# DLRM tower: per-turn schedule for table row sums, six piece slots that also hold the raw layer weights, and a new order for the last lookup turns

A Trainium2 kernel in raw Bass, reviewed for correctness before it was run.

## The reference

~~~python
import numpy as np
import jax
import jax.numpy as jnp
def _softmax(x, axis=-1):
    return jax.nn.softmax(x, axis=axis)
def _gelu(x):
    return jax.nn.gelu(x, approximate=True)
def _silu(x):
    return jax.nn.silu(x)
def _sigmoid(x):
    return jax.nn.sigmoid(x)
def _layernorm(x, axis=-1, eps=1e-05):
    m = jnp.mean(x, axis=axis, keepdims=True)
    v = jnp.var(x, axis=axis, keepdims=True)
    return (x - m) / jnp.sqrt(v + eps)
def _scatter_add(tgt, idx, src, axis=0):
    return tgt.at[idx].add(src)
def _segment_sum(src, seg, n):
    return jax.ops.segment_sum(src, seg, n)
kernel_name = 'mk_dlrm_tower_d1_rec_r8_eb1186'
def setup_inputs(seed: int=0):
    np.random.seed(seed)
    _w = jnp.asarray
    def _rec_inputs():
        import jax
        import jax.numpy as jnp
        _tk = jax.random.key(seed)
        dense_ctx = jax.random.normal(jax.random.fold_in(_tk, 190), (2048, 16), jnp.float32)
        ids = jnp.stack([jax.random.randint(jax.random.fold_in(_tk, 200 + f), (2048,), 0, v, jnp.int32) for f, v in enumerate([1000, 1000, 12500, 1250, 12500, 125000, 125000, 12500, 12500, 1000, 125000, 1250, 1250, 1000, 1250, 1250, 1000, 1000, 1250, 1000, 1250, 12500, 12500, 1000, 1000, 1250, 1000, 1250, 1000, 12500, 1250, 1250, 1000, 1000, 1250, 1000, 1000, 1250, 1250])], axis=1)
        tbl_0 = 0.05 * jax.random.normal(jax.random.fold_in(_tk, 500 + 0), (1000, 64), jnp.float32)
        tbl_1 = 0.05 * jax.random.normal(jax.random.fold_in(_tk, 500 + 1), (1000, 64), jnp.float32)
        tbl_2 = 0.05 * jax.random.normal(jax.random.fold_in(_tk, 500 + 2), (12500, 64), jnp.float32)
        tbl_3 = 0.05 * jax.random.normal(jax.random.fold_in(_tk, 500 + 3), (1250, 64), jnp.float32)
        tbl_4 = 0.05 * jax.random.normal(jax.random.fold_in(_tk, 500 + 4), (12500, 64), jnp.float32)
        tbl_5 = 0.05 * jax.random.normal(jax.random.fold_in(_tk, 500 + 5), (125000, 64), jnp.float32)
        tbl_6 = 0.05 * jax.random.normal(jax.random.fold_in(_tk, 500 + 6), (125000, 64), jnp.float32)
        tbl_7 = 0.05 * jax.random.normal(jax.random.fold_in(_tk, 500 + 7), (12500, 64), jnp.float32)
        tbl_8 = 0.05 * jax.random.normal(jax.random.fold_in(_tk, 500 + 8), (12500, 64), jnp.float32)
        tbl_9 = 0.05 * jax.random.normal(jax.random.fold_in(_tk, 500 + 9), (1000, 64), jnp.float32)
        tbl_10 = 0.05 * jax.random.normal(jax.random.fold_in(_tk, 500 + 10), (125000, 64), jnp.float32)
        tbl_11 = 0.05 * jax.random.normal(jax.random.fold_in(_tk, 500 + 11), (1250, 64), jnp.float32)
        tbl_12 = 0.05 * jax.random.normal(jax.random.fold_in(_tk, 500 + 12), (1250, 64), jnp.float32)
        tbl_13 = 0.05 * jax.random.normal(jax.random.fold_in(_tk, 500 + 13), (1000, 64), jnp.float32)
        tbl_14 = 0.05 * jax.random.normal(jax.random.fold_in(_tk, 500 + 14), (1250, 64), jnp.float32)
        tbl_15 = 0.05 * jax.random.normal(jax.random.fold_in(_tk, 500 + 15), (1250, 64), jnp.float32)
        tbl_16 = 0.05 * jax.random.normal(jax.random.fold_in(_tk, 500 + 16), (1000, 64), jnp.float32)
        tbl_17 = 0.05 * jax.random.normal(jax.random.fold_in(_tk, 500 + 17), (1000, 64), jnp.float32)
        tbl_18 = 0.05 * jax.random.normal(jax.random.fold_in(_tk, 500 + 18), (1250, 64), jnp.float32)
        tbl_19 = 0.05 * jax.random.normal(jax.random.fold_in(_tk, 500 + 19), (1000, 64), jnp.float32)
        tbl_20 = 0.05 * jax.random.normal(jax.random.fold_in(_tk, 500 + 20), (1250, 64), jnp.float32)
        tbl_21 = 0.05 * jax.random.normal(jax.random.fold_in(_tk, 500 + 21), (12500, 64), jnp.float32)
        tbl_22 = 0.05 * jax.random.normal(jax.random.fold_in(_tk, 500 + 22), (12500, 64), jnp.float32)
        tbl_23 = 0.05 * jax.random.normal(jax.random.fold_in(_tk, 500 + 23), (1000, 64), jnp.float32)
        tbl_24 = 0.05 * jax.random.normal(jax.random.fold_in(_tk, 500 + 24), (1000, 64), jnp.float32)
        tbl_25 = 0.05 * jax.random.normal(jax.random.fold_in(_tk, 500 + 25), (1250, 64), jnp.float32)
        tbl_26 = 0.05 * jax.random.normal(jax.random.fold_in(_tk, 500 + 26), (1000, 64), jnp.float32)
        tbl_27 = 0.05 * jax.random.normal(jax.random.fold_in(_tk, 500 + 27), (1250, 64), jnp.float32)
        tbl_28 = 0.05 * jax.random.normal(jax.random.fold_in(_tk, 500 + 28), (1000, 64), jnp.float32)
        tbl_29 = 0.05 * jax.random.normal(jax.random.fold_in(_tk, 500 + 29), (12500, 64), jnp.float32)
        tbl_30 = 0.05 * jax.random.normal(jax.random.fold_in(_tk, 500 + 30), (1250, 64), jnp.float32)
        tbl_31 = 0.05 * jax.random.normal(jax.random.fold_in(_tk, 500 + 31), (1250, 64), jnp.float32)
        tbl_32 = 0.05 * jax.random.normal(jax.random.fold_in(_tk, 500 + 32), (1000, 64), jnp.float32)
        tbl_33 = 0.05 * jax.random.normal(jax.random.fold_in(_tk, 500 + 33), (1000, 64), jnp.float32)
        tbl_34 = 0.05 * jax.random.normal(jax.random.fold_in(_tk, 500 + 34), (1250, 64), jnp.float32)
        tbl_35 = 0.05 * jax.random.normal(jax.random.fold_in(_tk, 500 + 35), (1000, 64), jnp.float32)
        tbl_36 = 0.05 * jax.random.normal(jax.random.fold_in(_tk, 500 + 36), (1000, 64), jnp.float32)
        tbl_37 = 0.05 * jax.random.normal(jax.random.fold_in(_tk, 500 + 37), (1250, 64), jnp.float32)
        tbl_38 = 0.05 * jax.random.normal(jax.random.fold_in(_tk, 500 + 38), (1250, 64), jnp.float32)
        _rk = jax.random.fold_in(_tk, 7)
        W_top1 = 0.0363456 * jax.random.normal(jax.random.fold_in(_tk, 801), (757, 512), jnp.float32)
        W_top2 = 0.0441942 * jax.random.normal(jax.random.fold_in(_tk, 802), (512, 256), jnp.float32)
        W_top3 = 0.0625 * jax.random.normal(jax.random.fold_in(_tk, 803), (256, 1), jnp.float32)
        b_top1 = jnp.zeros((512,), jnp.float32)
        b_top2 = jnp.zeros((256,), jnp.float32)
        return (dense_ctx, ids, tbl_0, tbl_1, tbl_2, tbl_3, tbl_4, tbl_5, tbl_6, tbl_7, tbl_8, tbl_9, tbl_10, tbl_11, tbl_12, tbl_13, tbl_14, tbl_15, tbl_16, tbl_17, tbl_18, tbl_19, tbl_20, tbl_21, tbl_22, tbl_23, tbl_24, tbl_25, tbl_26, tbl_27, tbl_28, tbl_29, tbl_30, tbl_31, tbl_32, tbl_33, tbl_34, tbl_35, tbl_36, tbl_37, tbl_38, W_top1, b_top1, W_top2, b_top2, W_top3)
    dense_ctx, ids, tbl_0, tbl_1, tbl_2, tbl_3, tbl_4, tbl_5, tbl_6, tbl_7, tbl_8, tbl_9, tbl_10, tbl_11, tbl_12, tbl_13, tbl_14, tbl_15, tbl_16, tbl_17, tbl_18, tbl_19, tbl_20, tbl_21, tbl_22, tbl_23, tbl_24, tbl_25, tbl_26, tbl_27, tbl_28, tbl_29, tbl_30, tbl_31, tbl_32, tbl_33, tbl_34, tbl_35, tbl_36, tbl_37, tbl_38, W_top1, b_top1, W_top2, b_top2, W_top3 = _rec_inputs()
    def _L0_rec_setup():
        import jax, jax.numpy as jnp
        import numpy as np
        NUM_FIELDS = 39
        _ROW, _COL = np.triu_indices(NUM_FIELDS, k=1)
        key = jax.random.key(seed)
        x = jax.random.normal(key, (2048, NUM_FIELDS, 64), dtype=jnp.float32)
        return {'x': x}
    _L0_rec_all = _L0_rec_setup()
    _L0_rec_in = {k: v for k, v in _L0_rec_all.items() if k in ()}
    del _L0_rec_all
    return {'dense_ctx': dense_ctx, 'ids': ids, 'tbl_0': tbl_0, 'tbl_1': tbl_1, 'tbl_2': tbl_2, 'tbl_3': tbl_3, 'tbl_4': tbl_4, 'tbl_5': tbl_5, 'tbl_6': tbl_6, 'tbl_7': tbl_7, 'tbl_8': tbl_8, 'tbl_9': tbl_9, 'tbl_10': tbl_10, 'tbl_11': tbl_11, 'tbl_12': tbl_12, 'tbl_13': tbl_13, 'tbl_14': tbl_14, 'tbl_15': tbl_15, 'tbl_16': tbl_16, 'tbl_17': tbl_17, 'tbl_18': tbl_18, 'tbl_19': tbl_19, 'tbl_20': tbl_20, 'tbl_21': tbl_21, 'tbl_22': tbl_22, 'tbl_23': tbl_23, 'tbl_24': tbl_24, 'tbl_25': tbl_25, 'tbl_26': tbl_26, 'tbl_27': tbl_27, 'tbl_28': tbl_28, 'tbl_29': tbl_29, 'tbl_30': tbl_30, 'tbl_31': tbl_31, 'tbl_32': tbl_32, 'tbl_33': tbl_33, 'tbl_34': tbl_34, 'tbl_35': tbl_35, 'tbl_36': tbl_36, 'tbl_37': tbl_37, 'tbl_38': tbl_38, 'W_top1': W_top1, 'b_top1': b_top1, 'W_top2': W_top2, 'b_top2': b_top2, 'W_top3': W_top3}
def reference(dense_ctx, ids, tbl_0, tbl_1, tbl_2, tbl_3, tbl_4, tbl_5, tbl_6, tbl_7, tbl_8, tbl_9, tbl_10, tbl_11, tbl_12, tbl_13, tbl_14, tbl_15, tbl_16, tbl_17, tbl_18, tbl_19, tbl_20, tbl_21, tbl_22, tbl_23, tbl_24, tbl_25, tbl_26, tbl_27, tbl_28, tbl_29, tbl_30, tbl_31, tbl_32, tbl_33, tbl_34, tbl_35, tbl_36, tbl_37, tbl_38, W_top1, b_top1, W_top2, b_top2, W_top3):
    import jax
    import jax.numpy as jnp
    def _L0_rec_ref(x):
        import jax, jax.numpy as jnp
        import numpy as np
        NUM_FIELDS = 39
        _ROW, _COL = np.triu_indices(NUM_FIELDS, k=1)
        s = jnp.sum(x, axis=-1)
        return s[:, _ROW] * s[:, _COL]
    e = jnp.stack([tbl_0[ids[:, 0]], tbl_1[ids[:, 1]], tbl_2[ids[:, 2]], tbl_3[ids[:, 3]], tbl_4[ids[:, 4]], tbl_5[ids[:, 5]], tbl_6[ids[:, 6]], tbl_7[ids[:, 7]], tbl_8[ids[:, 8]], tbl_9[ids[:, 9]], tbl_10[ids[:, 10]], tbl_11[ids[:, 11]], tbl_12[ids[:, 12]], tbl_13[ids[:, 13]], tbl_14[ids[:, 14]], tbl_15[ids[:, 15]], tbl_16[ids[:, 16]], tbl_17[ids[:, 17]], tbl_18[ids[:, 18]], tbl_19[ids[:, 19]], tbl_20[ids[:, 20]], tbl_21[ids[:, 21]], tbl_22[ids[:, 22]], tbl_23[ids[:, 23]], tbl_24[ids[:, 24]], tbl_25[ids[:, 25]], tbl_26[ids[:, 26]], tbl_27[ids[:, 27]], tbl_28[ids[:, 28]], tbl_29[ids[:, 29]], tbl_30[ids[:, 30]], tbl_31[ids[:, 31]], tbl_32[ids[:, 32]], tbl_33[ids[:, 33]], tbl_34[ids[:, 34]], tbl_35[ids[:, 35]], tbl_36[ids[:, 36]], tbl_37[ids[:, 37]], tbl_38[ids[:, 38]]], axis=1)
    z = _L0_rec_ref(e)
    z = z.reshape(z.shape[0], -1)
    h = jnp.concatenate([z, dense_ctx], axis=1)
    h = jnp.maximum(h @ W_top1 + b_top1, 0.0)
    h = jnp.maximum(h @ W_top2 + b_top2, 0.0)
    y = h @ W_top3
    return y
_drawn_inputs = setup_inputs
def setup_inputs(seed=0):
    import zlib
    import numpy as np
    out = dict(_drawn_inputs(seed))
    spreads = {'b_top1': (0.0, 0.1), 'b_top2': (0.0, 0.1)}
    factors = {}
    for name, (base, spread) in spreads.items():
        noise = np.random.default_rng([zlib.crc32(name.encode()), seed]).standard_normal(out[name].shape)
        drawn = base * np.exp(spread * noise) if base else spread * noise
        out[name] = jnp.asarray(drawn.astype(out[name].dtype))
    for name, factor in factors.items():
        out[name] = (out[name] * factor).astype(out[name].dtype)
    return out
~~~

## The kernel before

This version passed the check below.

Parts that the change does not touch are left out, as marked.

~~~python
import numpy as np
import concourse.bass as bass
from concourse import mybir
from contextlib import ExitStack
P = 128
B = 2048
T = B // P
VOCAB = [1000, 1000, 12500, 1250, 12500, 125000, 125000, 12500, 12500, 1000, 125000, 1250, 1250,
         1000, 1250, 1250, 1000, 1000, 1250, 1000, 1250, 12500, 12500, 1000, 1000, 1250, 1000, 1250,
         1000, 12500, 1250, 1250, 1000, 1000, 1250, 1000, 1000, 1250, 1250]
NF = len(VOCAB)
D = 64
ND = NF // 2
NPAIR = NF * ND
NDENSE = 16
K1 = 6
COLS = K1 * P
N1 = 512
N2 = 256
M1 = N1 // P
M2 = N2 // P
TT = 2
NB = TT * P
STEPS = T // TT
N_BIG = 1
AHEAD = 4
ROWS_PER_PIECE = 32
PIECE_SLOTS = 4
ON_SCALAR = (5, 8)
ON_TENSOR = (3, 6)
STREAM = (0, 1, 2, 3, 5, 4, 6, "big", "big", 8, 7, "big", "big")
BIG_TURNS = {16: 0, 17: 1, 20: 2, 21: 3, 28: 4, 29: 5, 31: 6}
ROW_TURNS = {14: (0, 0), 15: (0, 1), 32: (1, 0), 33: (1, 1)}
A_RING = 2
HOT_RING = 4
SEL_RING = 3
SMALL_LOW = 32
BIG_LOW = P
BIG_COLS = -(-12500 // BIG_LOW)
def plan():
    big = [f for f in range(NF) if VOCAB[f] > 1250]
    big.sort(key=lambda f: VOCAB[f])
    streamed, gathered = big[:N_BIG], big[N_BIG:]
    left = sorted((f for f in range(NF) if VOCAB[f] <= 1250), key=lambda f: -VOCAB[f])
    groups = []
    while left:
        group, used = [], 0
        for f in list(left):
            need = -(-VOCAB[f] // SMALL_LOW)
            if len(group) < P // SMALL_LOW and used + need <= P:
                group.append((f, used))
                used += need
                left.remove(f)
        groups.append(group)
    return gathered, streamed, groups
GATHERED, STREAMED, GROUPS = plan()
NG = len(GATHERED)
NS = len(GROUPS)
NQ = NS + N_BIG
ORDER = GATHERED + [f for group in GROUPS for f, _ in group] + STREAMED
F = NF - NG
KF = 4 * F + 1
SMALL = F - N_BIG
BASE = [sum(len(g) for g in GROUPS[:q]) for q in range(NQ)]
LANES = P // AHEAD
ONE_AT = P - 1
assert N_BIG == 1 and F <= LANES and BASE[NS - 1] + 4 <= LANES
BIG_PIECES = [min(ROWS_PER_PIECE, BIG_COLS - c) for c in range(0, BIG_COLS, ROWS_PER_PIECE)]
CENTRE = (P // 2, BIG_COLS // 2)
def build(nc, ids, dense, tables, small_rows, big_rows, coef, const, w1, w2, b2, w3, out):
# ... lines 71 to 73 left out
    ALU = mybir.AluOpType
    ACT = mybir.ActivationFunctionType
    AX = mybir.AxisListType
    with ExitStack() as ctx:
        def sb(name, shape, dt=f32):
            return ctx.enter_context(nc.sbuf_tensor(name, shape, dt))
        def bank(name):
            return ctx.enter_context(nc.psum_tensor(name, [P, 2 * NB], f32))
        def sem(name):
            return ctx.enter_context(nc.semaphore(name))
        ids_sb = sb("ids_sb", [P, T, NF], i32)
        index = sb("index", [P, 2, TT, NG], i32)
        rows = sb("rows", [P, 2, TT, NG * D])
        digits = sb("digits", [P, T, 2 * F], i32)
# ... lines 88 to 97 left out
        looked_T = sb("looked_T", [P, NB])
        piece = sb("piece", [P, PIECE_SLOTS, ROWS_PER_PIECE * D])
        sums = sb("sums", [P, NS, SMALL_LOW])
        table = sb("table", [P, NQ, P])
        table_hi, table_lo = sb("table_hi", [P, NQ, P], f32r), sb("table_lo", [P, NQ, P], f32r)
        onehot = sb("onehot", [P, HOT_RING, 2, NB], f32r)
        kept = sb("kept", [P, SEL_RING, NB])
        kept_parts = sb("kept_parts", [P, 2, 2, NB], f32r)
        s = sb("s", [P, T, NF + ND])
        z = sb("z", [P, 2, TT, COLS])
        dense_sb = sb("dense_sb", [P, T, NDENSE])
        ident = sb("ident", [P, P])
        w1_raw = sb("w1_raw", [P, K1, N1])
        w2_raw = sb("w2_raw", [P, M1, N2])
        w1_hi, w1_lo = sb("w1_hi", [P, K1, N1], f32r), sb("w1_lo", [P, K1, N1], f32r)
        w2_hi, w2_lo = sb("w2_hi", [P, M1, N2], f32r), sb("w2_lo", [P, M1, N2], f32r)
        b2_sb = sb("b2_sb", [P, M2])
        w3_sb = sb("w3_sb", [P, M2])
        zt_hi, zt_lo = sb("zt_hi", [P, K1 * NB], f32r), sb("zt_lo", [P, K1 * NB], f32r)
        h1_hi, h1_lo = sb("h1_hi", [P, M1 * NB], f32r), sb("h1_lo", [P, M1 * NB], f32r)
        h2 = sb("h2", [P, M2, NB])
        y = sb("y", [P, T])
        zt_ps = [bank("zt_ps0"), bank("zt_ps1")]
# ... lines 121 to 128 left out
        first_ps = zt_ps[0][0:LANES, 0:NB]
        back_first = zt_ps[1][:, 0:NB].rearrange("p (t e f) -> p t e f", t=TT, f=LANES)
        back_ps = s_ps[:, NB:2 * NB].rearrange("p (t e f) -> p t e f", t=TT, f=LANES)
        featT_banks = [zt_ps[0], zt_ps[1], zt_ps[1], zt_ps[1]]
        row_ps = zt_ps[1][:, NB:NB + len(ON_TENSOR) * SMALL_LOW]
        ids_in, const_in = sem("ids_in"), sem("const_in")
        coef_in = [sem("coef_in0"), sem("coef_in1")]
        w1_in = [sem("w1_in0"), sem("w1_in1")]
        piece_in = [sem(f"piece_in{n}") for n in range(PIECE_SLOTS)]
        dense_in, w2_in, small_in, y_out = sem("dense_in"), sem("w2_in"), sem("small_in"), sem("y_out")
        gathered = [sem("gathered0"), sem("gathered1")]
        ident_zero, ident_made, pad_made, index_made = (sem("ident_zero"), sem("ident_made"),
# ... lines 141 to 145 left out
        piece_summed, row_summed, tensor_summed = (sem("piece_summed"), sem("row_summed"),
                                                   sem("tensor_summed"))
        table_made, table_hi_made, table_split = (sem("table_made"), sem("table_hi_made"),
                                                  sem("table_split"))
        a_done, onehot_made, sel_done, kept_made = (sem("a_done"), sem("onehot_made"), sem("sel_done"),
# ... lines 151 to 153 left out
        summed, s_doubled, z_made, dense_copied = (sem("summed"), sem("s_doubled"), sem("z_made"),
                                                   sem("dense_copied"))
        w1_hi_made, w2_hi_made, w1_split, w2_split = (sem("w1_hi_made"), sem("w2_hi_made"),
                                                      sem("w1_split"), sem("w2_split"))
        zt_done, zt_hi_made, zt_lo_made = sem("zt_done"), sem("zt_hi_made"), sem("zt_lo_made")
        h1_done, h1_hi_made, h1_lo_made = sem("h1_done"), sem("h1_hi_made"), sem("h1_lo_made")
        h2_done, h2_made, y_done, y_made = sem("h2_done"), sem("h2_made"), sem("y_done"), sem("y_made")
        pieces, col = [], 0
        for q in STREAM:
            if q == "big":
                pieces.append((NS, col, min(ROWS_PER_PIECE, BIG_COLS - col)))
                col += ROWS_PER_PIECE
            else:
                pieces.append((q, 0, SMALL_LOW))
        assert len(pieces) == NS + len(BIG_PIECES) and col >= BIG_COLS
        def piece_of(q, c=0):
            return [n for n, (of, _, _) in enumerate(pieces) if of == q][c]
        def summed_by_vector(n):
            return sum((2 if count > ROWS_PER_PIECE // 2 else 1) for q, _, count in pieces[:n + 1]
                       if q not in ON_SCALAR + ON_TENSOR)
        def summed_by_scalar(n):
            return SMALL_LOW * sum(q in ON_SCALAR for q, _, _ in pieces[:n + 1])
        def summed_by_tensor(n):
            return sum(q in ON_TENSOR for q, _, _ in pieces[:n + 1])
        LAST = NQ - 2
        turns = [(q, e) for q in range(LAST) for e in range(AHEAD)]
        turns += [(q, 0) for q in (LAST, LAST + 1)]
        FIRST_DONE = len(turns) - 1
        turns += [(q, e) for e in range(1, AHEAD) for q in (LAST, LAST + 1)]
        def first_turn(q):
            return [of for of, _ in turns].index(q)
        def share(n, q, total, start, count):
            turn = n - (first_turn(q) - start)
            if not 0 <= turn < count:
                return range(0)
            return range(total * turn // count, total * (turn + 1) // count)
        COEF_FIRST = 2 * 2 * P
        LOOKING = STEPS - AHEAD
        block = ctx.enter_context(nc.Block())
        @block.sync
        def _(sp):
            sp.dma_start(ids_sb[:, :, :], ids.rearrange("(p t) f -> p t f", t=T)).then_inc(ids_in, 16)
            sp.dma_start(const_sb[:, :], const).then_inc(const_in, 16)
            for n, (q, col, count) in enumerate(pieces):
                if n == 0:
                    sp.dma_start(coef_raw[0:KF, 0:COEF_FIRST], coef[:, 0:COEF_FIRST]).then_inc(
                        coef_in[0], 16)
                if n == 1:
                    sp.dma_start(coef_raw[0:KF, COEF_FIRST:], coef[:, COEF_FIRST:]).then_inc(
                        coef_in[1], 16)
                if n >= PIECE_SLOTS:
                    if pieces[n - PIECE_SLOTS][0] in ON_SCALAR:
                        sp.wait_ge(row_summed, summed_by_scalar(n - PIECE_SLOTS))
                    elif pieces[n - PIECE_SLOTS][0] in ON_TENSOR:
                        sp.wait_ge(tensor_summed, summed_by_tensor(n - PIECE_SLOTS))
                    else:
                        sp.wait_ge(piece_summed, summed_by_vector(n - PIECE_SLOTS))
                src = (small_rows[q] if q < NS
                       else big_rows[q - NS][:, col * D:(col + count) * D])
                sp.dma_start(piece[:, n % PIECE_SLOTS, 0:count * D], src).then_inc(
                    piece_in[n % PIECE_SLOTS], 16)
            w1_chunks = w1.rearrange("(k p) n -> p k n", p=P)
            for half in range(2):
                part = slice(half * K1 // 2, (half + 1) * K1 // 2)
                sp.dma_start(w1_raw[:, part, :], w1_chunks[:, part, :]).then_inc(w1_in[half], 16)
            sp.dma_start(dense_sb[:, :, :], dense.rearrange("(p t) d -> p t d", t=T)).then_inc(dense_in, 16)
            sp.dma_start(w2_raw[:, :, :], w2.rearrange("(k p) n -> p k n", p=P)).then_inc(w2_in, 16)
            sp.dma_start(b2_sb[:, :], b2).then_inc(small_in, 16)
            sp.dma_start(w3_sb[:, :], w3).then_inc(small_in, 16)
            sp.wait_ge(y_made, STEPS)
            sp.dma_start(out.rearrange("(p t) o -> p (t o)", t=T), y[:, :]).then_inc(y_out, 16)
            sp.wait_ge(y_out, 16)
        @block.gpsimd
        def _(pool):
            def gather(g, slot):
                nc.gpsimd.tensor_copy(index[:, slot, :, :],
                                      ids_sb[:, bass.ds(g * TT, TT), 0:NG]).then_inc(index_made, 1)
                pool.wait_ge(index_made, g + 1)
                pool.nop(nofuse=True)
                for t in range(TT):
                    for f in range(NG):
                        nc.gpsimd.indirect_dma_start(
                            out=rows[:, slot, t, f * D:(f + 1) * D], out_offset=None, in_=tables[f],
                            in_offset=bass.IndirectOffsetOnAxis(ap=index[:, slot, t, f:f + 1], axis=0),
                        ).then_inc(gathered[slot], 16)
            nc.gpsimd.memset(ident[:, :], 0.0).then_inc(ident_zero, 1)
            pool.wait_ge(ident_zero, 1)
# ... lines 241 to 254 left out
        def _(dve):
# ... lines 256 to 268 left out
            def features_of(half):
                now = slice(half * T // 2, (half + 1) * T // 2)
                nc.vector.tensor_tensor(feat[:, now, 0:2 * F], digits[:, now, :],
                                        centre.unsqueeze(1).broadcast_to((P, T // 2, 2 * F)),
                                        ALU.subtract).then_inc(feat_made, 1)
                dve.wait_ge(feat_made, 2 + 2 * half)
                nc.vector.tensor_tensor(feat[:, now, 2 * F:4 * F], feat[:, now, 0:2 * F],
                                        feat[:, now, 0:2 * F], ALU.mult).then_inc(feat_made, 1)
            def sum_part(q, n, col, count):
                dve.wait_ge(piece_in[n % PIECE_SLOTS], 16 * (n // PIECE_SLOTS + 1))
                at = col - pieces[n][1]
                to = sums[:, q, col:col + count] if q < NS else table[:, q, col:col + count]
                nc.vector.tensor_reduce(
                    to, piece[:, n % PIECE_SLOTS, at * D:(at + count) * D].rearrange("p (r d) -> p r d", d=D),
                    axis=AX.X, op=ALU.add).then_inc(piece_summed, 1)
            def sum_half(q, half):
                sum_part(q, piece_of(q), half * SMALL_LOW // 2, SMALL_LOW // 2)
            def sum_big(part):
                col = part * ROWS_PER_PIECE // 2
                sum_part(NS, piece_of(NS, part // 2), col, min(ROWS_PER_PIECE // 2, BIG_COLS - col))
            def place(q):
                own = sums[:, q, :]
                if q in ON_SCALAR:
                    dve.wait_ge(row_summed, summed_by_scalar(piece_of(q)))
                elif q in ON_TENSOR:
                    dve.wait_ge(tensor_summed, summed_by_tensor(piece_of(q)))
                    at = ON_TENSOR.index(q) * SMALL_LOW
                    own = row_ps[:, at:at + SMALL_LOW]
                else:
                    dve.wait_ge(piece_summed, summed_by_vector(piece_of(q)))
                nc.vector.tensor_tensor(
                    table[:, q, :].rearrange("p (j c) -> p j c", j=4),
                    own.unsqueeze(1).broadcast_to((P, 4, SMALL_LOW)),
                    blocks[:, q, :].unsqueeze(2).broadcast_to((P, 4, SMALL_LOW)),
                    ALU.mult).then_inc(table_made, 1)
            def table_high(q):
                if q < NS:
                    dve.wait_ge(table_made, q + 1)
                else:
                    dve.wait_ge(table_zero, 1)
                    dve.wait_ge(piece_summed, summed_by_vector(len(pieces) - 1))
                nc.vector.tensor_copy(table_hi[:, q, :], table[:, q, :]).then_inc(table_hi_made, 1)
            def table_low(q):
                dve.wait_ge(table_hi_made, q + 1)
                nc.vector.tensor_tensor(table_lo[:, q, :], table[:, q, :], table_hi[:, q, :].bitcast(f32),
                                        ALU.subtract).then_inc(table_split, 1)
            def keep(n):
                dve.wait_ge(sel_done, n + 1)
                nc.vector.tensor_tensor(kept[:, n % SEL_RING, :], onehot[:, n % HOT_RING, 1, :].bitcast(f32),
                                        sel_banks[n % SEL_RING][:, 0:NB], ALU.mult).then_inc(kept_made, 1)
            def keep_parts(n, slot):
                dve.wait_ge(sel_done, n + 1)
                nc.vector.tensor_tensor(kept_parts[:, slot, :, :],
                                        onehot[:, slot, 1:2, :].bitcast(f32).broadcast_to((P, 2, NB)),
                                        sel_ps[:, :].rearrange("p (h b) -> p h b", h=2),
                                        ALU.mult).then_inc(kept_made, 1)
            def row_sums(g, slot, t, uses):
                dve.wait_ge(gathered[slot], TT * NG * 16 * uses)
                nc.vector.tensor_reduce(s[:, bass.ds(g * TT + t, 1), 0:NG],
                                        rows[:, slot, t, :].rearrange("p (o f d) -> p o f d", o=1, d=D),
                                        axis=AX.X, op=ALU.add).then_inc(summed, 1)
            def double(g, looks):
# ... lines 331 to 334 left out
                dve.wait_ge(s_doubled, g + 1)
            def pairs(g, slot, t):
                window = bass.AP(s, 1, [[T * (NF + ND), P], [NF + ND, T], [1, ND], [1, NF]])
                now = bass.ds(g * TT + t, 1)
# ... lines 339 to 342 left out
            def zt_low(g, parity, c):
                dve.wait_ge(zt_hi_made, 3 * g + c + 1)
                part = slice(2 * c * NB, 2 * (c + 1) * NB)
                nc.vector.tensor_tensor(zt_lo[:, part], zt_ps[(3 * parity + c) % 2][:, :],
                                        zt_hi[:, part].bitcast(f32), ALU.subtract).then_inc(zt_lo_made, 1)
            def h1_low(g, c):
                dve.wait_ge(h1_hi_made, 2 * g + c + 1)
                part = slice(2 * c * NB, 2 * (c + 1) * NB)
                nc.vector.scalar_tensor_tensor(out=h1_lo[:, part], in0=h1_ps[c][:, :], scalar=0.0,
                                               in1=h1_hi[:, part].bitcast(f32),
                                               op0=ALU.max, op1=ALU.subtract).then_inc(h1_lo_made, 1)
            def step(g, parity, looking, uses, looks):
                def keeps(first, last):
# ... lines 356 to 369 left out
                keeps(4, 5)
                if fetched and looking:
                    row_sums(g + 2, parity, 0, uses)
                keeps(5, 6)
                if fetched and looking:
                    row_sums(g + 2, parity, 1, uses)
                keeps(6, 7)
                h1_low(g, 1)
# ... lines 378 to 382 left out
                keeps(8, NQ)
                if more:
                    zt_low(g + 1, nxt, 2)
                if fetched and not looking:
                    for t in range(TT):
                        row_sums(g + 2, parity, t, uses)
            def w1_low(half):
                part = slice(half * K1 // 2, (half + 1) * K1 // 2)
                dve.wait_ge(w1_hi_made, half + 1)
                nc.vector.tensor_tensor(w1_lo[:, part, :], w1_raw[:, part, :], w1_hi[:, part, :].bitcast(f32),
                                        ALU.subtract).then_inc(w1_split, 1)
            nc.vector.memset(feat[:, :, 4 * F:KF], 1.0).then_inc(feat_made, 1)
            nc.vector.memset(table[:, NS:NQ, BIG_COLS:P], 0.0).then_inc(table_zero, 1)
            make_digits()
            features_of(0)
            for half in range(2):
                sum_half(0, half)
            place(0)
            table_high(0)
            table_low(0)
            features_of(1)
            dve.wait_ge(windows_zero, 1)
            nc.vector.tensor_copy(windows[:, 0, ONE_AT:ONE_AT + 4],
                                  const_sb[:, 4 * NS:4 * NS + 4]).then_inc(ones_made, 1)
            nc.vector.tensor_copy(windows[:, 1, ONE_AT:ONE_AT + 1],
                                  const_sb[:, 4 * NS + 4:4 * NS + 5]).then_inc(ones_made, 1)
            for n, (q, e) in enumerate(turns[:FIRST_DONE + 1]):
                ahead = q + 1
                if ahead < NS:
                    if e < 2 and ahead not in ON_SCALAR + ON_TENSOR:
                        sum_half(ahead, e)
                    if e == 2:
                        place(ahead)
                    if e == 3:
                        table_high(ahead)
                        table_low(ahead)
                if n in BIG_TURNS:
                    sum_big(BIG_TURNS[n])
                if n == max(BIG_TURNS) + 1:
                    table_high(NS)
                    table_low(NS)
                if n in ROW_TURNS:
                    g, t = ROW_TURNS[n]
                    row_sums(g, g, t, 1)
                keep(n)
            keep(FIRST_DONE + 1)
            keep(FIRST_DONE + 2)
            keep(FIRST_DONE + 3)
            double(0, 1)
            pairs(0, 0, 0)
            keep(FIRST_DONE + 4)
            pairs(0, 0, 1)
            for n in range(FIRST_DONE + 5, len(turns)):
                keep(n)
            w1_low(0)
            w1_low(1)
            zt_low(0, 0, 0)
            zt_low(0, 0, 1)
            zt_low(0, 0, 2)
            dve.wait_ge(w2_hi_made, 1)
            nc.vector.tensor_tensor(w2_lo[:, :, :], w2_raw[:, :, :], w2_hi[:, :, :].bitcast(f32),
                                    ALU.subtract).then_inc(w2_split, 1)
            with dve.Fori(0, LOOKING // 2) as i:
                for j in range(2):
                    step(2 * i + j, j, True, i + 2, 2 * i + j + 2)
            for g in range(LOOKING, STEPS):
                step(g, g % 2, False, g // 2 + 2, min(g, LOOKING) + 2)
        @block.scalar
        def _(act):
            def one_hot(n, bank_, slot):
                act.wait_ge(a_done, n + 1)
                nc.scalar.activation(onehot[:, slot, :, :].rearrange("p a b -> p (a b)"), bank_[:, :],
                                     ACT.Relu).then_inc(onehot_made, 1)
            def copy_looked(source, lanes, count):
                act.wait_ge(looked_done, count)
                nc.scalar.activation(looked_T[0:lanes, :], source, ACT.Copy).then_inc(looked_copied, 1)
            def place_looked(g, source, lane, steps, count):
                act.wait_ge(back_done, count)
                for t in range(TT):
                    nc.scalar.activation(
                        s[:, bass.ds(g * TT, steps * TT), NG:NF].rearrange(
                            "p (e t) f -> p e t f", t=TT)[:, :, t, :],
                        source[:, t, lane:lane + steps, 0:F], ACT.Copy).then_inc(looked_made, 1)
            def w1_high(half):
                part = slice(half * K1 // 2, (half + 1) * K1 // 2)
                act.wait_ge(w1_in[half], 16)
                nc.scalar.activation(w1_hi[:, part, :], w1_raw[:, part, :], ACT.Copy).then_inc(w1_hi_made, 1)
            def coefs(first, last, half):
                act.wait_ge(coef_in[half], 16)
                nc.scalar.activation(coef_sb[0:KF, :, :, :].rearrange("p q a m -> p (q a m)")[:, first:last],
                                     coef_raw[0:KF, first:last], ACT.Copy).then_inc(coef_made, 1)
            def feature_copy(c):
                act.wait_ge(featT_done, c + 1)
                nc.scalar.activation(featT[0:KF, c * 4 * P:(c + 1) * 4 * P], featT_banks[c][0:KF, :],
                                     ACT.Copy).then_inc(featT_made, 1)
            def sum_rows(q, rows_):
                slot = piece_of(q) % PIECE_SLOTS
                act.wait_ge(piece_in[slot], 16 * (piece_of(q) // PIECE_SLOTS + 1))
                for row in rows_:
                    there = piece[:, slot, row * D:(row + 1) * D]
                    nc.scalar.activation(there, there, ACT.Copy,
                                         accum_out=sums[:, q, row:row + 1]).then_inc(row_summed, 1)
            def dense_copy(g, slot):
                nc.scalar.activation(z[:, slot, :, NPAIR:NPAIR + NDENSE], dense_sb[:, bass.ds(g * TT, TT), :],
                                     ACT.Copy).then_inc(dense_copied, 1)
            def zt_high(g, parity, c):
                act.wait_ge(zt_done, 3 * g + c + 1)
                nc.scalar.activation(zt_hi[:, 2 * c * NB:2 * (c + 1) * NB],
                                     zt_ps[(3 * parity + c) % 2][:, :], ACT.Copy).then_inc(zt_hi_made, 1)
            def h1_high(g, c):
                act.wait_ge(h1_done, 2 * g + c + 1)
                nc.scalar.activation(h1_hi[:, 2 * c * NB:2 * (c + 1) * NB], h1_ps[c][:, :],
                                     ACT.Relu).then_inc(h1_hi_made, 1)
            def step(g, parity, looking, more):
# ... lines 497 to 521 left out
                if looking:
                    place_looked(g + AHEAD, back_ps, 0, 1, g + 3)
                act.wait_ge(y_done, g + 1)
                nc.scalar.activation(y[:, bass.ds(g * TT, TT)], h2_ps[:, 0:TT], ACT.Copy).then_inc(y_made, 1)
            feature_copy(0)
            coefs(0, COEF_FIRST, 0)
            feature_copy(1)
            for n, (q, e) in enumerate(turns):
                if n == 1:
                    coefs(COEF_FIRST, NQ * 2 * P, 1)
                if n == 2:
                    act.wait_ge(ones_made, 2)
                    nc.scalar.activation(windows_r[:, :, :], windows[:, :, :],
                                         ACT.Copy).then_inc(windows_made, 1)
                if n == FIRST_DONE + 6:
                    place_looked(0, back_first, 0, 1, 1)
                if n >= HOT_RING:
                    act.wait_ge(kept_made, n - HOT_RING + 1)
                one_hot(n, a_banks[n % A_RING], n % HOT_RING)
                if n in (3, first_turn(LAST) - 1):
                    feature_copy(2 if n == 3 else 3)
                if n == FIRST_DONE + 3:
                    w1_high(0)
                if n == FIRST_DONE + 4:
                    copy_looked(first_ps, LANES, 1)
                if n == FIRST_DONE + 6:
                    w1_high(1)
                for summed_group in ON_SCALAR:
                    rows_ = share(n, summed_group, SMALL_LOW, 10, 8)
                    if rows_:
                        sum_rows(summed_group, rows_)
            copy_looked(looked_ps, P, 2)
            act.wait_ge(dense_in, 16)
            dense_copy(0, 0)
            zt_high(0, 0, 0)
            zt_high(0, 0, 1)
            place_looked(1, back_ps, 1, AHEAD - 1, 2)
            act.wait_ge(w2_in, 16)
            nc.scalar.activation(w2_hi[:, :, :], w2_raw[:, :, :], ACT.Copy).then_inc(w2_hi_made, 1)
            zt_high(0, 0, 2)
            act.wait_ge(small_in, 32)
            with act.Fori(0, LOOKING // 2) as i:
                for j in range(2):
                    step(2 * i + j, j, True, True)
            for g in range(LOOKING, STEPS):
                step(g, g % 2, False, g + 1 < STEPS)
        @block.tensor
        def _(pe):
# ... lines 570 to 574 left out
            def select(n, q):
                for half, part in enumerate((table_hi, table_lo)):
                    last = nc.tensor.matmul(sel_banks[n % SEL_RING][:, 0:NB], part[:, q, :],
                                            onehot[:, n % HOT_RING, 0, :], start=(half == 0), stop=(half == 1))
                last.then_inc(sel_done, 1)
            def select_parts(q, slot):
                for half, part in enumerate((table_hi, table_lo)):
                    last = nc.tensor.matmul(sel_ps[:, half * NB:(half + 1) * NB], part[:, q, :],
                                            onehot[:, slot, 0, :], start=True, stop=True)
                last.then_inc(sel_done, 1)
            def window(q, values, lane, lanes):
                first = ONE_AT - BASE[q] - lane
                return values[:, int(q >= NS), first:first + lanes]
            def collect(n, q, e):
                of_first = [n for n, (_, e) in enumerate(turns) if e == 0]
                of_others = [n for n, (_, e) in enumerate(turns) if e > 0]
                numbers, to, lane, lanes = ((of_first, first_ps, 0, LANES) if e == 0 else
                                            (of_others, looked_ps, e * LANES, P))
                last = nc.tensor.matmul(to, window(q, windows, lane, lanes), kept[:, n % SEL_RING, :],
                                        start=(n == numbers[0]), stop=(n == numbers[-1]))
                if n == numbers[-1]:
                    last.then_inc(looked_done, 1)
            def sum_rows(q, chunks):
                slot = piece_of(q) % PIECE_SLOTS
                pe.wait_ge(piece_in[slot], 16 * (piece_of(q) // PIECE_SLOTS + 1))
                at = ON_TENSOR.index(q) * SMALL_LOW
                pe.wait_ge(featT_made, 3)
                if at > 0:
                    pe.wait_ge(table_made, ON_TENSOR[ON_TENSOR.index(q) - 1] + 1)
                for c in chunks:
                    last = nc.tensor.matmul(row_ps[:, at + 2 * c:at + 2 * c + 2],
                                            piece[:, slot, c * P:(c + 1) * P], halves, start=True, stop=True)
                if c == SMALL_LOW // 2 - 1:
                    last.then_inc(tensor_summed, 1)
            def collect_parts(q, slot):
                for half in range(2):
                    last = nc.tensor.matmul(looked_ps[0:LANES, :], window(q, windows_r, 0, LANES),
                                            kept_parts[:, slot, half, :], start=(q == 0 and half == 0),
                                            stop=(q == NQ - 1 and half == 1))
                return last
            def turn_back(target, count):
                pe.wait_ge(looked_copied, count)
                for t in range(TT):
                    last = nc.tensor.transpose(target[:, t, :, :].rearrange("p e f -> p (e f)"),
# ... lines 619 to 627 left out
            def transpose_z(g, parity, c, first=False):
                if not (first and c < 2):
                    pe.wait_ge(zt_lo_made, 3 * g + c - 1)
                for k in range(2):
# ... lines 632 to 635 left out
                last.then_inc(zt_done, 1)
            def product(out_ap, lhs, rhs, n_chunks, chunks, m):
                terms = [(0, 0), (0, 1), (1, 0)]
                for k in chunks:
# ... lines 640 to 658 left out
            def step(g, parity, looking, more):
# ... lines 660 to 694 left out
                if looking:
                    pe.wait_ge(kept_made, AHEAD * NQ + (g + 1) * NQ)
                    collect_parts(NQ - 1, (NQ - 1) % 2).then_inc(looked_done, 1)
                second_layer(1, 1)
# ... lines 699 to 708 left out
            def turn_features(c):
                pe.wait_ge(feat_made, 3 if c < 2 else 5)
                if c == 3:
                    pe.wait_ge(featT_made, 3)
                    pe.wait_ge(table_made, max(ON_TENSOR) + 1)
                for t in range(4):
                    last = nc.tensor.transpose(featT_banks[c][0:KF, t * P:(t + 1) * P],
# ... lines 716 to 722 left out
            for n in range(A_RING):
                select_inputs(*turns[n], a_banks[n])
            for n, (q, e) in enumerate(turns):
                pe.wait_ge(onehot_made, n + 1)
                later = n + A_RING
                if later < len(turns):
                    if turns[later][0] == 2 and turns[later][1] == 0:
                        pe.wait_ge(coef_made, 2)
                    select_inputs(*turns[later], a_banks[later % A_RING])
                if n == FIRST_DONE + 4:
                    pe.wait_ge(featT_made, 4)
                    turn_first()
                if n >= SEL_RING:
                    pe.wait_ge(kept_made, n - SEL_RING + 1)
                if n == first_turn(q):
                    pe.wait_ge(table_split, q + 1)
                select(n, q)
                if n in (0, first_turn(LAST) - 4):
                    turn_features(2 if n == 0 else 3)
                if n == 2:
                    pe.wait_ge(ones_made, 2)
                    pe.wait_ge(const_in, 16)
                if n >= 2:
                    pe.wait_ge(kept_made, n - 1)
                    collect(n - 2, *turns[n - 2])
                for summed_group in ON_TENSOR:
                    chunks = share(n, summed_group, SMALL_LOW // 2, 10, 8)
                    if chunks:
                        sum_rows(summed_group, chunks)
            for n in range(len(turns) - 2, len(turns)):
                pe.wait_ge(kept_made, n + 1)
                collect(n, *turns[n])
            pe.wait_ge(pad_made, 2)
            pe.wait_ge(z_made, TT)
            pe.wait_ge(dense_copied, 1)
            transpose_z(0, 0, 0, first=True)
# ... lines 759 to 770 left out
def pair_rows():
    number = {}
    for i in range(NF):
        for j in range(i + 1, NF):
            number[i, j] = len(number)
    found = []
    for d in range(1, ND + 1):
# ... lines 778 to 781 left out
def coefficients():
    c = np.zeros((KF, NQ, 2, P), np.int16)
    def put(q, side, at, feature, p):
        c[side * F + feature, q, side, at] = 2 * p
        c[(2 + side) * F + feature, q, side, at] = -1
# ... lines 787 to 817 left out
def kernel(**inputs):
# ... lines 819 to 822 left out
    def put(name, a):
        a = np.ascontiguousarray(a)
        arrays[f"in_{name}"] = a
        return nc.dram_tensor(f"in_{name}", a.shape, mybir.dt.from_np(a.dtype), kind="ExternalInput").ap()
# ... lines 827 to 850 left out
    out = nc.dram_tensor("out_0", (B, 1), mybir.dt.float32, kind="ExternalOutput").ap()
# ... lines 852 to 855 left out
~~~

## The change

The change replaces the rule-based placement of table row sums with explicit per-turn schedules for the scalar, tensor and vector engines, so that each group is summed before its table is placed. The streaming buffer grows from four to six slots. Its slots 1 to 3 later receive the raw first- and second-layer weights, so SBUF use does not grow. The last eight lookup turns are reordered to give the big table more time, and the row sums of step 1 move behind the first `zt_low` calls.

~~~diff
--- before.py
+++ after.py
@@ -24,14 +24,16 @@
 STEPS = T // TT
 N_BIG = 1
 AHEAD = 4
 ROWS_PER_PIECE = 32
-PIECE_SLOTS = 4
-ON_SCALAR = (5, 8)
-ON_TENSOR = (3, 6)
-STREAM = (0, 1, 2, 3, 5, 4, 6, "big", "big", 8, 7, "big", "big")
-BIG_TURNS = {16: 0, 17: 1, 20: 2, 21: 3, 28: 4, 29: 5, 31: 6}
-ROW_TURNS = {14: (0, 0), 15: (0, 1), 32: (1, 0), 33: (1, 1)}
+PIECE_SLOTS = 6
+ON_SCALAR = {4: (6, 8), 7: (18, 8)}
+ON_TENSOR = {6: (12, 10)}
+ON_VECTOR = {0: (1, 0), 1: (1, 1), 4: (2, 0), 5: (2, 1), 8: (3, 0), 9: (3, 1), 16: (5, 0), 17: (5, 1),
+             22: ("big", 0), 23: ("big", 1), 28: (8, 0), 29: (8, 1), 30: ("big", 2), 31: ("big", 3),
+             32: ("big", 4), 33: ("big", 5), 34: ("big", 6)}
+STREAM = (0, 1, 2, 4, 3, 6, 5, 7, "big", 8, "big", "big", "big")
+ROW_TURNS = {14: (0, 0), 15: (0, 1)}
 A_RING = 2
 HOT_RING = 4
 SEL_RING = 3
 SMALL_LOW = 32
@@ -106,10 +108,10 @@
         s = sb("s", [P, T, NF + ND])
         z = sb("z", [P, 2, TT, COLS])
         dense_sb = sb("dense_sb", [P, T, NDENSE])
         ident = sb("ident", [P, P])
-        w1_raw = sb("w1_raw", [P, K1, N1])
-        w2_raw = sb("w2_raw", [P, M1, N2])
+        w1_raw = [piece[:, slot, 0:K1 // 2 * N1].rearrange("p (k n) -> p k n", n=N1) for slot in (1, 2)]
+        w2_raw = piece[:, 3, 0:M1 * N2].rearrange("p (k n) -> p k n", n=N2)
         w1_hi, w1_lo = sb("w1_hi", [P, K1, N1], f32r), sb("w1_lo", [P, K1, N1], f32r)
         w2_hi, w2_lo = sb("w2_hi", [P, M1, N2], f32r), sb("w2_lo", [P, M1, N2], f32r)
         b2_sb = sb("b2_sb", [P, M2])
         w3_sb = sb("w3_sb", [P, M2])
@@ -169,56 +171,63 @@
         def piece_of(q, c=0):
             return [n for n, (of, _, _) in enumerate(pieces) if of == q][c]
         def summed_by_vector(n):
             return sum((2 if count > ROWS_PER_PIECE // 2 else 1) for q, _, count in pieces[:n + 1]
-                       if q not in ON_SCALAR + ON_TENSOR)
+                       if q not in ON_SCALAR and q not in ON_TENSOR)
         def summed_by_scalar(n):
             return SMALL_LOW * sum(q in ON_SCALAR for q, _, _ in pieces[:n + 1])
         def summed_by_tensor(n):
             return sum(q in ON_TENSOR for q, _, _ in pieces[:n + 1])
         LAST = NQ - 2
         turns = [(q, e) for q in range(LAST) for e in range(AHEAD)]
-        turns += [(q, 0) for q in (LAST, LAST + 1)]
-        FIRST_DONE = len(turns) - 1
-        turns += [(q, e) for e in range(1, AHEAD) for q in (LAST, LAST + 1)]
+        turns += [(LAST, 0), (LAST, 1), (LAST + 1, 0), (LAST, 2), (LAST + 1, 1), (LAST, 3),
+                  (LAST + 1, 2), (LAST + 1, 3)]
+        FIRST_DONE = turns.index((LAST + 1, 0))
         def first_turn(q):
             return [of for of, _ in turns].index(q)
-        def share(n, q, total, start, count):
-            turn = n - (first_turn(q) - start)
-            if not 0 <= turn < count:
+        def share(n, span, total):
+            turn = n - span[0]
+            if not 0 <= turn < span[1]:
                 return range(0)
-            return range(total * turn // count, total * (turn + 1) // count)
+            return range(total * turn // span[1], total * (turn + 1) // span[1])
+        FEATURES_TURN = 28
         COEF_FIRST = 2 * 2 * P
         LOOKING = STEPS - AHEAD
         block = ctx.enter_context(nc.Block())
         @block.sync
         def _(sp):
             sp.dma_start(ids_sb[:, :, :], ids.rearrange("(p t) f -> p t f", t=T)).then_inc(ids_in, 16)
             sp.dma_start(const_sb[:, :], const).then_inc(const_in, 16)
+            def wait_summed(n):
+                if pieces[n][0] in ON_SCALAR:
+                    sp.wait_ge(row_summed, summed_by_scalar(n))
+                elif pieces[n][0] in ON_TENSOR:
+                    sp.wait_ge(tensor_summed, summed_by_tensor(n))
+                else:
+                    sp.wait_ge(piece_summed, summed_by_vector(n))
+            def last_in(slot):
+                return max(n for n in range(len(pieces)) if n % PIECE_SLOTS == slot)
             for n, (q, col, count) in enumerate(pieces):
                 if n == 0:
                     sp.dma_start(coef_raw[0:KF, 0:COEF_FIRST], coef[:, 0:COEF_FIRST]).then_inc(
                         coef_in[0], 16)
                 if n == 1:
                     sp.dma_start(coef_raw[0:KF, COEF_FIRST:], coef[:, COEF_FIRST:]).then_inc(
                         coef_in[1], 16)
                 if n >= PIECE_SLOTS:
-                    if pieces[n - PIECE_SLOTS][0] in ON_SCALAR:
-                        sp.wait_ge(row_summed, summed_by_scalar(n - PIECE_SLOTS))
-                    elif pieces[n - PIECE_SLOTS][0] in ON_TENSOR:
-                        sp.wait_ge(tensor_summed, summed_by_tensor(n - PIECE_SLOTS))
-                    else:
-                        sp.wait_ge(piece_summed, summed_by_vector(n - PIECE_SLOTS))
+                    wait_summed(n - PIECE_SLOTS)
                 src = (small_rows[q] if q < NS
                        else big_rows[q - NS][:, col * D:(col + count) * D])
                 sp.dma_start(piece[:, n % PIECE_SLOTS, 0:count * D], src).then_inc(
                     piece_in[n % PIECE_SLOTS], 16)
             w1_chunks = w1.rearrange("(k p) n -> p k n", p=P)
             for half in range(2):
                 part = slice(half * K1 // 2, (half + 1) * K1 // 2)
-                sp.dma_start(w1_raw[:, part, :], w1_chunks[:, part, :]).then_inc(w1_in[half], 16)
+                wait_summed(last_in(1 + half))
+                sp.dma_start(w1_raw[half], w1_chunks[:, part, :]).then_inc(w1_in[half], 16)
             sp.dma_start(dense_sb[:, :, :], dense.rearrange("(p t) d -> p t d", t=T)).then_inc(dense_in, 16)
-            sp.dma_start(w2_raw[:, :, :], w2.rearrange("(k p) n -> p k n", p=P)).then_inc(w2_in, 16)
+            wait_summed(last_in(3))
+            sp.dma_start(w2_raw, w2.rearrange("(k p) n -> p k n", p=P)).then_inc(w2_in, 16)
             sp.dma_start(b2_sb[:, :], b2).then_inc(small_in, 16)
             sp.dma_start(w3_sb[:, :], w3).then_inc(small_in, 16)
             sp.wait_ge(y_made, STEPS)
             sp.dma_start(out.rearrange("(p t) o -> p (t o)", t=T), y[:, :]).then_inc(y_out, 16)
@@ -291,9 +300,9 @@
                 if q in ON_SCALAR:
                     dve.wait_ge(row_summed, summed_by_scalar(piece_of(q)))
                 elif q in ON_TENSOR:
                     dve.wait_ge(tensor_summed, summed_by_tensor(piece_of(q)))
-                    at = ON_TENSOR.index(q) * SMALL_LOW
+                    at = list(ON_TENSOR).index(q) * SMALL_LOW
                     own = row_ps[:, at:at + SMALL_LOW]
                 else:
                     dve.wait_ge(piece_summed, summed_by_vector(piece_of(q)))
                 nc.vector.tensor_tensor(
@@ -388,9 +397,9 @@
                         row_sums(g + 2, parity, t, uses)
             def w1_low(half):
                 part = slice(half * K1 // 2, (half + 1) * K1 // 2)
                 dve.wait_ge(w1_hi_made, half + 1)
-                nc.vector.tensor_tensor(w1_lo[:, part, :], w1_raw[:, part, :], w1_hi[:, part, :].bitcast(f32),
+                nc.vector.tensor_tensor(w1_lo[:, part, :], w1_raw[half], w1_hi[:, part, :].bitcast(f32),
                                         ALU.subtract).then_inc(w1_split, 1)
             nc.vector.memset(feat[:, :, 4 * F:KF], 1.0).then_inc(feat_made, 1)
             nc.vector.memset(table[:, NS:NQ, BIG_COLS:P], 0.0).then_inc(table_zero, 1)
             make_digits()
@@ -407,28 +416,29 @@
             nc.vector.tensor_copy(windows[:, 1, ONE_AT:ONE_AT + 1],
                                   const_sb[:, 4 * NS + 4:4 * NS + 5]).then_inc(ones_made, 1)
             for n, (q, e) in enumerate(turns[:FIRST_DONE + 1]):
                 ahead = q + 1
+                if n in ON_VECTOR:
+                    of, part = ON_VECTOR[n]
+                    if of == "big":
+                        sum_big(part)
+                    else:
+                        sum_half(of, part)
                 if ahead < NS:
-                    if e < 2 and ahead not in ON_SCALAR + ON_TENSOR:
-                        sum_half(ahead, e)
-                    if e == 2:
+                    if n == first_turn(ahead) - 2:
                         place(ahead)
-                    if e == 3:
+                    if n == first_turn(ahead) - 1:
                         table_high(ahead)
                         table_low(ahead)
-                if n in BIG_TURNS:
-                    sum_big(BIG_TURNS[n])
-                if n == max(BIG_TURNS) + 1:
+                if n == max(ON_VECTOR):
                     table_high(NS)
                     table_low(NS)
                 if n in ROW_TURNS:
                     g, t = ROW_TURNS[n]
                     row_sums(g, g, t, 1)
                 keep(n)
-            keep(FIRST_DONE + 1)
-            keep(FIRST_DONE + 2)
-            keep(FIRST_DONE + 3)
+            for n in range(FIRST_DONE + 1, FIRST_DONE + 4):
+                keep(n)
             double(0, 1)
             pairs(0, 0, 0)
             keep(FIRST_DONE + 4)
             pairs(0, 0, 1)
@@ -438,10 +448,12 @@
             w1_low(1)
             zt_low(0, 0, 0)
             zt_low(0, 0, 1)
             zt_low(0, 0, 2)
+            for t in range(TT):
+                row_sums(1, 1, t, 1)
             dve.wait_ge(w2_hi_made, 1)
-            nc.vector.tensor_tensor(w2_lo[:, :, :], w2_raw[:, :, :], w2_hi[:, :, :].bitcast(f32),
+            nc.vector.tensor_tensor(w2_lo[:, :, :], w2_raw, w2_hi[:, :, :].bitcast(f32),
                                     ALU.subtract).then_inc(w2_split, 1)
             with dve.Fori(0, LOOKING // 2) as i:
                 for j in range(2):
                     step(2 * i + j, j, True, i + 2, 2 * i + j + 2)
@@ -465,9 +477,9 @@
                         source[:, t, lane:lane + steps, 0:F], ACT.Copy).then_inc(looked_made, 1)
             def w1_high(half):
                 part = slice(half * K1 // 2, (half + 1) * K1 // 2)
                 act.wait_ge(w1_in[half], 16)
-                nc.scalar.activation(w1_hi[:, part, :], w1_raw[:, part, :], ACT.Copy).then_inc(w1_hi_made, 1)
+                nc.scalar.activation(w1_hi[:, part, :], w1_raw[half], ACT.Copy).then_inc(w1_hi_made, 1)
             def coefs(first, last, half):
                 act.wait_ge(coef_in[half], 16)
                 nc.scalar.activation(coef_sb[0:KF, :, :, :].rearrange("p q a m -> p (q a m)")[:, first:last],
                                      coef_raw[0:KF, first:last], ACT.Copy).then_inc(coef_made, 1)
@@ -532,33 +544,31 @@
                 if n == 2:
                     act.wait_ge(ones_made, 2)
                     nc.scalar.activation(windows_r[:, :, :], windows[:, :, :],
                                          ACT.Copy).then_inc(windows_made, 1)
-                if n == FIRST_DONE + 6:
-                    place_looked(0, back_first, 0, 1, 1)
                 if n >= HOT_RING:
                     act.wait_ge(kept_made, n - HOT_RING + 1)
                 one_hot(n, a_banks[n % A_RING], n % HOT_RING)
-                if n in (3, first_turn(LAST) - 1):
+                if n in (3, FEATURES_TURN + 3):
                     feature_copy(2 if n == 3 else 3)
                 if n == FIRST_DONE + 3:
                     w1_high(0)
                 if n == FIRST_DONE + 4:
                     copy_looked(first_ps, LANES, 1)
-                if n == FIRST_DONE + 6:
-                    w1_high(1)
-                for summed_group in ON_SCALAR:
-                    rows_ = share(n, summed_group, SMALL_LOW, 10, 8)
+                for summed_group, span in ON_SCALAR.items():
+                    rows_ = share(n, span, SMALL_LOW)
                     if rows_:
                         sum_rows(summed_group, rows_)
+            place_looked(0, back_first, 0, 1, 1)
+            w1_high(1)
             copy_looked(looked_ps, P, 2)
             act.wait_ge(dense_in, 16)
             dense_copy(0, 0)
             zt_high(0, 0, 0)
             zt_high(0, 0, 1)
             place_looked(1, back_ps, 1, AHEAD - 1, 2)
             act.wait_ge(w2_in, 16)
-            nc.scalar.activation(w2_hi[:, :, :], w2_raw[:, :, :], ACT.Copy).then_inc(w2_hi_made, 1)
+            nc.scalar.activation(w2_hi[:, :, :], w2_raw, ACT.Copy).then_inc(w2_hi_made, 1)
             zt_high(0, 0, 2)
             act.wait_ge(small_in, 32)
             with act.Fori(0, LOOKING // 2) as i:
                 for j in range(2):
@@ -596,12 +606,13 @@
                     last.then_inc(looked_done, 1)
             def sum_rows(q, chunks):
                 slot = piece_of(q) % PIECE_SLOTS
                 pe.wait_ge(piece_in[slot], 16 * (piece_of(q) // PIECE_SLOTS + 1))
-                at = ON_TENSOR.index(q) * SMALL_LOW
+                at = list(ON_TENSOR).index(q) * SMALL_LOW
                 pe.wait_ge(featT_made, 3)
-                if at > 0:
-                    pe.wait_ge(table_made, ON_TENSOR[ON_TENSOR.index(q) - 1] + 1)
+                before = [of for of in ON_TENSOR if of < q]
+                if before:
+                    pe.wait_ge(table_made, max(before) + 1)
                 for c in chunks:
                     last = nc.tensor.matmul(row_ps[:, at + 2 * c:at + 2 * c + 2],
                                             piece[:, slot, c * P:(c + 1) * P], halves, start=True, stop=True)
                 if c == SMALL_LOW // 2 - 1:
@@ -736,18 +747,18 @@
                     pe.wait_ge(kept_made, n - SEL_RING + 1)
                 if n == first_turn(q):
                     pe.wait_ge(table_split, q + 1)
                 select(n, q)
-                if n in (0, first_turn(LAST) - 4):
+                if n in (0, FEATURES_TURN):
                     turn_features(2 if n == 0 else 3)
                 if n == 2:
                     pe.wait_ge(ones_made, 2)
                     pe.wait_ge(const_in, 16)
                 if n >= 2:
                     pe.wait_ge(kept_made, n - 1)
                     collect(n - 2, *turns[n - 2])
-                for summed_group in ON_TENSOR:
-                    chunks = share(n, summed_group, SMALL_LOW // 2, 10, 8)
+                for summed_group, span in ON_TENSOR.items():
+                    chunks = share(n, span, SMALL_LOW // 2)
                     if chunks:
                         sum_rows(summed_group, chunks)
             for n in range(len(turns) - 2, len(turns)):
                 pe.wait_ge(kept_made, n + 1)
~~~

## The check

The check is the build for the chip, then a run in the instruction-level simulator with its race detector on. The run must end, and the outputs must be finite and agree with the reference within bounds. The ways it can end:

A. it passes
B. a data race: two accesses to the same memory (SBUF, PSUM or DRAM) that nothing orders, a PSUM bank conflict among them
C. a semaphore race: a wait that different increments can meet, or an increment or clear that is not ordered with a wait and can change what the wait sees
D. deadlock or hang: instructions wait on each other for ever, whether the build finds the cycle, the simulator stops, or the run times out
E. NaN or inf turns up in an output or on the way
F. wrong values: finite, but they differ from the reference by more than the check allows
G. a read of memory that was never written or still holds another tile's data, or an access out of bounds
H. the build refuses the kernel: no space, an operand or instruction that the hardware rules do not allow, or a check of the builder such as low-precision accumulation
I. the chip stops the program with an error

## The review, before the run

Sizes first. `plan()` gathers nine fields, streams one and packs 29 small fields into nine groups. So NS=9, NQ=10, LAST=8, F=30 and KF=121. Turns 32 to 39 become (8,0), (8,1), (9,0), (8,2), (9,1), (8,3), (9,2), (9,3), and FIRST_DONE is 34.

**Weights inside `piece` slots (riskiest).** The stream numbers are n0 q0, n1 q1, n2 q2, n3 q4, n4 q3, n5 q6, n6 q5, n7 q7, n8 big, n9 q8, n10 to n12 big.
- `last_in(1)`, `last_in(2)` and `last_in(3)` are 7, 8 and 9. No later piece touches slots 1 to 3.
- Half 0 of w1 waits `row_summed` ≥ 64, which covers the in-place scalar writes of q7. Half 1 waits `piece_summed` ≥ 12 and w2 waits ≥ 14.
- Readers follow `w1_in`/`w2_in`, then `w1_hi_made`/`w2_hi_made`, as before.
- The views need 1536 and 1024 of 2048 elements. SBUF gains 16 KiB and loses 12+4 KiB per partition.

**`piece_summed` order.** The thresholds assume vector sums in stream order. `ON_VECTOR` runs 1, 2, 3, 5, big 0–1, 8, big 2–6 after group 0. The cumulative counts are 2, 4, 6, 8, 10, 12, 14, 16, 18, 19, equal to `summed_by_vector` at n0, 1, 2, 4, 6, 8, 9, 10, 11, 12. Big part 6 sums two columns at 96.

**Slot reuse.** `piece_in[n % PIECE_SLOTS]` waits are 16, 32, 48 by `n // 6 + 1`. Each reload follows `wait_summed(n - PIECE_SLOTS)`, so one DMA per slot is in flight. The latest producers SP needs are scalar turn 13 for n9, tensor turn 21 for n11, scalar turn 25 for w1 and vector turn 29 for w2. The earliest consumers are vector turn 28 for n9, vector turn 32 for n11, scalar turn 37 for w1 and, for w2, the scalar engine after its loop. No cycle appears.

**Scalar and tensor spans.** Group 4 is summed on turns 6–13 and placed at 14 (`row_summed` 32). Group 7 runs on 18–25 and is placed at 26 (64). Group 6 runs on PE turns 12–21; sixteen chunks over ten turns end at chunk 15, which raises `tensor_summed` before `place(6)` at 22.

**Table order.** `place(q)` falls at 4q−2 and the split at 4q−1 for q=1..8. Group 9 is split at vector turn 34, before `keep(34)`. PE waits `table_split` ≥ 10 at `first_turn(9)` = 34, and the vector engine needs nothing from that select first.

**End of the lookup (least trust).** `place_looked(0, …)` and `w1_high(1)` now follow the scalar loop.
- The last `first_ps` collect is n=34, at PE turn 36. Scalar turn 38 copies it; PE turn 38 runs `turn_first`.
- The vector engine finishes `keep(37)` and then blocks in `double(0, 1)` on `looked_made`.
- Scalar turn 39 needs only `kept_made` ≥ 36 and `a_done` ≥ 40, issued at PE turn 37. It leaves the loop and finds `back_done` = 1.
- PE turn 39 needs at most `kept_made` ≥ 38, already met. `keep(38)`, `keep(39)` and the last collects follow.

**PSUM.** `row_ps` is read by `place(6)`; `turn_features(3)` at PE turn 28 waits `table_made` ≥ 7. `turn_first` waits `featT_made` ≥ 4. The z transpose into `zt_ps[1]` waits `z_made`, which follows `double` and so the scalar read of `back_first`. The two open accumulation groups stay in separate banks, `zt_ps[0]` and `looked_ps`. The Trainium skill's PSUM page says a `first_mm` clears its whole bank in the written quadrants; none lands on an open group. `looked_T` is rewritten only after `back_done`.

**`row_sums(1, …)` later.** `summed` still counts in step order and reaches 4 before step 0. Nothing before the loop needs step 1's rows.

**Numerics and unseen code.** The arithmetic is unchanged apart from which engine sums a group. Host code must transpose the layout for groups in `ON_TENSOR`; membership and `len` work on a dict. An unseen tuple concatenation or `.index` would fail, but every visible one was converted.

Chances: A 88, B 3, C 1, D 3, E 0.5, F 2, G 0.5, H 2, I 0.

Forecast: A

## The result

The version passed the check.

## Why

The pass agrees with the counts below. No earlier try and no run with a part left out is shown, so each slip named here is reasoned and not run.

**Weights in used slots.** With six slots, the last pieces in slots 1, 2 and 3 are n7 (group 7), n8 (the first big piece) and n9 (group 8). The reload test covers only `wait_summed(n - PIECE_SLOTS)`, which says nothing about those three. The new lines `wait_summed(last_in(1 + half))` and `wait_summed(last_in(3))` do: `row_summed` 64, then `piece_summed` 12 and 14. Group 7 matters most, because the scalar engine also writes its rows in place (`there, there`). Without the wait, the load of w1 half 0 could meet those reads and writes. The weight loads raise `w1_in` and `w2_in`, so the `piece_in` counts do not move.

**Counters that name no group.** `summed_by_vector` counts along `STREAM`, so at each count that a wait names, the vector engine must have summed the groups that `STREAM` puts first. It does: groups 0, 1, 2, 3, 5, then big parts 0 and 1, then 8, then big parts 2 to 6, ending at 19. Had group 8 been summed before big parts 0 and 1, a count of 12 would have let w1 half 1 load over a big piece not yet summed. `row_summed` has the same need. Group 4 takes turns 6–13 and group 7 takes 18–25, so 32 means exactly group 4.

**Each sum before its place.** `place(q)` comes at turn 4q−2. Groups 2, 3, 5 and 8 are summed by turns 5, 9, 17 and 29 and placed at 6, 10, 18 and 30. Group 6 ends on PE turn 21 and is placed at 22. The vector engine waits there before `keep(22)`, and PE turn 21 needs only `kept_made` 20, so no cycle closes.

**Big table.** `if n == max(ON_VECTOR):` fires at turn 34, after the last big part in the same turn and before `keep(34)`. PE first uses group 9 at turn 34 and waits `table_split` 10. The vector engine gives it without needing that select.

**End of the turns.** `FIRST_DONE` moved from 33 to 34 while `len(turns)` stayed 40. The old test `n == FIRST_DONE + 6` would now be 40, past the last turn 39. Left inside the loop, `place_looked(0, …)` would never be issued. The change puts it after the loop.

In code order, the vector engine runs `keep(35)` to `keep(37)` and then `double(0, 1)`, whose wait stands in lines left out. Scalar turn 39 needs `kept_made` 36 and `a_done` 40. PE issues turn 39's input at its turn 37. The transposition behind `back_done` runs at PE turn 38 after scalar turn 38 copies `first_ps`. None of this needs `keep(38)`. One `keep` fewer before `double` would have held PE turn 39, which waits `kept_made` 38, until the vector engine left `double`; scalar could still have left its loop.

**PSUM.** `row_ps` shares `zt_ps[1]` with the feature transposes. PE waits `featT_made` 3 before writing the sums, and `table_made` 7 before `turn_features(3)` overwrites them.

The host layout for group 6, the bodies of `double` and `turn_first` and the gather loop are left out. Only the pass speaks for them.

## On a chip

The pass does not show whether the new schedule is faster, or how close the chip's own fp32 sums come on the engines that now sum each group; nothing shown measures either. The Trainium skill's page on PSUM says a collision in one bank and quadrant gives an error or wrong data on the chip, so the semaphore orders around `zt_ps[1]` must hold there too. The printed lines supply most of the orders named under Why, but some lines are left out and no chip run is shown.

## The review in hindsight

The forecast was right. What decided it was putting numbers on the shared counters: cumulative counts 2 to 19 for `piece_summed` set against `summed_by_vector`, and thresholds 64, 12 and 14 for the three weight loads. That closed the slot sharing, the riskiest part.

Its trace of the last turns was also sound, and it gave that place the least trust: scalar turn 39 needs only `kept_made` 36, and PE turn 39 at most 38, both reached before `double(0, 1)` blocks.

One step is thinner than it could be. It says `place_looked(0, …)` and `w1_high(1)` "now follow the scalar loop" without saying why the old guards had to go. `FIRST_DONE + 6` is now 40 and the last turn is 39, so the old guards could never fire. The same check should be run on each remaining test of that kind: `FIRST_DONE + 3` and `FIRST_DONE + 4` give 37 and 38 and still fire.

## What to carry to other kernels

When a list of turns is reordered, compute every guard derived from an index in it and confirm that the loop still reaches that number; a guard that never fires drops an increment that another engine may wait for.
When a semaphore counts work without naming it, list the increments in issue order and compare them with the order that the threshold formula assumes.
When a used buffer takes on a second role, find the last use of each slot on every engine and check that the new writer waits for each of them, as the ring's own reload test does not cover the last piece in a slot.
